# Feed-forward, attention and routed expert layers over sixteen sequences of 256 tokens

A Trainium2 kernel in raw Bass, and a series of changes to it. Each change is traced through the code, then its result is given.

A Python scheduler, `Order`, first lays one list of numbered steps from the estimates in `TAKES`; two `stream` generators carry the feed-forward chunks, and further jobs carry attention and the expert layers. Every engine then walks that same list and emits its own part of each step. Feed-forward matmuls use float32r operands split into a high and a low part, and the weights' low part is multiplied in the later steps only if a flag read at run time is nonzero. Results pass through the eight banks of `PSA`, and `Ring` objects hand out shared slots, such as those of `G` and `XT`, once the steps that last used them are done by the estimates. Order between engines comes mostly from semaphores that each count one engine's part of one kind of step, with waits computed from step numbers.

## The inputs

The reference program's inputs, by name, type and shape:

~~~text
L0_attn_x: float32 [16, 256, 128]
L0_attn_W_theta: float32 [32, 128]
L0_attn_W_phi: float32 [32, 128]
L0_attn_W_g: float32 [128, 128]
L0_ffn_w1_w: float32 [512, 128]
L0_ffn_w1_s: float32 [512]
L0_ffn_w2_w: float32 [512, 128]
L0_ffn_w2_s: float32 [512]
L0_ffn_h1_w: float32 [512, 512]
L0_ffn_h1_s: float32 [512]
L0_ffn_h2_w: float32 [512, 512]
L0_ffn_h2_s: float32 [512]
L0_ffn_w3_w: float32 [128, 512]
L0_ffn_w3_s: float32 [128]
L1_attn_W_Q: float32 [128, 128]
L1_attn_W_K: float32 [128, 128]
L1_attn_W_V: float32 [128, 128]
L1_attn_W_O: float32 [128, 128]
L1_ffn_Wr: float32 [8, 128]
L1_ffn_A: float32 [8, 64, 128]
L1_ffn_Bw: float32 [8, 128, 64]
~~~

## The kernel

This version passes the check below. Parts that the changes do not touch are left out, as marked.

~~~python
from contextlib import ExitStack
from dataclasses import dataclass, field
import numpy as np
import concourse.bass as bass
from concourse import mybir
F32 = mybir.dt.float32
F32R = mybir.dt.float32r
BF16 = mybir.dt.bfloat16
ALU = mybir.AluOpType
ACT = mybir.ActivationFunctionType
AX = mybir.AxisListType.X
NB = 16
S = 256
D = 128
HID = 512
NC = 8
TC = 512
NH = 16
DHEAD = 8
EPS = 1e-5
NEG = -1.0e30
SCALE = float(1.0 / np.sqrt(np.float32(DHEAD)))
PARTS = [(0, 1024), (1024, 3072), (3072, 5632)]
@dataclass
class Step:
# ... lines 26 to 34 left out
    b: int = 0
    b2: int = 0
    i: int = 0
    x: int = 0
    emptied: list = field(default_factory=list)
    emptied2: list = field(default_factory=list)
    given: object = None
    src: object = None
    at: dict = field(default_factory=dict)
    done: float = 0.0
TAKES = {
    "weights": [("V", 3.0)], "scan": [("A", 2.0)], "second_parts": [("V", 0.6)], "flag": [("P", 0.1), ("V", 0.1)],
    "mark": [("P", 1.0)], "stat": [("V", 1.35)], "power": [("G", 1.15)], "scaled": [("V", 0.1)], "norm": [("V", 0.52), ("G", 1.56)], "norm_a": [("A", 1.55)],
    "xtf": [("P", 0.5), ("A", 0.5), ("V", 0.6)], "xta": [("P", 0.5), ("A", 0.5)], "xtp": [("P", 0.5), ("A", 0.5)],
    "up": [("P", 0.97)], "silu": [("A", 0.57)], "mul": [("V", 0.66)], "split": [("A", 0.51), ("V", 0.6)],
    "hid": [("P", 0.96)], "gelu": [("A", 0.69)], "down": [("P", 0.96)], "y": [("A", 0.57)],
    "back": [("P", 0.45), ("V", 0.6)], "theta": [("P", 0.98), ("A", 0.48)], "phi": [("P", 0.51), ("A", 0.35)],
    "pg": [("P", 1.0), ("A", 0.3)], "att0": [("P", 1.07), ("V", 0.6)],
    "table": [("P", 0.9), ("V", 0.6)], "logit": [("P", 0.6), ("V", 1.4)], "tanh": [("A", 0.12)], "gate": [("V", 0.2)],
    "pick": [("G", 3.0)], "expert": [("P", 1.05), ("V", 0.6)], "qk": [("P", 0.95), ("V", 0.6)],
    "turned": [("G", 1.25)], "cast0": [("A", 0.53), ("S", 1.0), ("D", 4.0)], "rest0": [("G", 1.15)],
    "cast1": [("A", 0.53), ("S", 1.0), ("D", 4.0)], "rest1": [("G", 1.15), ("S", 1.0), ("D", 4.0)],
    "reloc": [("S", 2.0), ("D", 6.0)], "value": [("P", 1.1), ("A", 0.52)], "vexp": [("A", 0.31)],
    "ones": [("G", 2.7)], "pass1": [("P", 0.52), ("V", 0.86)], "peak": [("V", 0.6)],
    "max_out": [("P", 0.22), ("V", 0.2), ("S", 1.0), ("D", 2.6)],
    "pass2": [("P", 0.28), ("A", 0.69), ("G", 0.6)], "weigh": [("P", 0.88), ("A", 0.28)],
    "ot_out": [("S", 0.5), ("D", 6.0)], "vl_in": [("S", 0.9), ("D", 4.0)], "recip": [("V", 1.67)],
    "norm_out": [("G", 0.7)], "proj": [("P", 0.72), ("V", 0.34)], "store": [("S", 0.5)],
}
KINDS = {"up": "r", "hid": "r", "down": "r", "pass1": "h", "pass2": "h"}
TABLES = {"silu": "silu", "gelu": "gelu", "pass2": "exp"}
WAKE = 0.15
AHEAD = 0.0
KEPT = 4
QUEUED = 1.5
LEAD = 14
QUEUE = [(0, 0), (0, 1), (0, 2)] + [(p, c - 3 * p) for c in range(3, NC) for p in (0, 1)] + [(1, 5), (1, 6), (1, 7)]
class Ring:
    def __init__(self, ids):
        self.ids, self.i = list(ids), -1
        self.free = {k: [] for k in self.ids}
    def get(self, order):
        while True:
            for k in range(len(self.ids)):
                i = self.ids[(self.i + 1 + k) % len(self.ids)]
                free = self.free[i]
                if free is not None and order.left(free) <= order.clock["P"] + AHEAD:
                    self.i = self.ids.index(i)
                    self.free[i] = None
                    return i, free
            yield
class Order:
# ... lines 87 to 116 left out
    def put(self, name, **k):
        n = self.count.get(name, 0)
        self.count[name] = n + 1
        st = Step(name, n, **k)
        self.steps.append(st)
        src = list(st.src) if isinstance(st.src, (list, tuple)) else [st.src]
        if name in ("hid", "down"):
            src = src[st.x:st.x + 2]
        t = max([s.at["A"] if s.name in ("cast0", "cast1") else s.done for s in src if s is not None] + [self.left(st.emptied), 0.0 if name == "pass2" else self.left(st.emptied2)])
        for eng, us in TAKES[name]:
            if eng == "D":
                t += us
                continue
            if eng == "P":
                kind = KINDS.get(name, "f")
                us += 0.08 * (kind != self.pe)
                self.pe = kind
            if eng == "A" and name in TABLES:
                us += 1.3 * (TABLES[name] != self.table)
                self.table = TABLES[name]
            if eng == "A" and name == "tanh" and self.table == "silu":
                us += 1.3
                self.table = "gelu"
            s0 = max(t, self.clock[eng])
            self.note(eng, s0, s0 + us, name)
            st.at[eng] = self.clock[eng] = s0 + us
            t = st.at[eng] + WAKE
        st.done = t
        return st
    def note(self, eng, a, z, name):
        pass
    def left(self, steps):
        return max([s.at["A"] if s.name == "pass2" else s.at["P"] + 0.5 if s.name == "logit" else s.done
                    for s in steps or []] + [0.0])
    def add(self, prio, job):
        self.jobs.append((prio, len(self.steps), job))
    def run(self):
        while self.jobs:
            n = len(self.steps)
            self.jobs.sort(key=lambda j: (j[0]() if callable(j[0]) else j[0], j[1]))
            for j in list(self.jobs):
                if next(j[2], "end") == "end":
                    self.jobs.remove(j)
                if len(self.steps) > n:
                    break
            else:
                self.clock["P"] += 0.1
                assert self.clock["P"] < 1e4, "no job can go on"
    def until(self, t):
        while self.clock["P"] + AHEAD < t:
            yield
    def single(self):
        while True:
            ok = [b for b in range(6) if self.bank[b] is not None and self.left(self.bank[b]) <= self.clock["P"] + AHEAD]
            if ok:
                b = min(ok, key=lambda b: self.left(self.bank[b]))
                free, self.bank[b] = self.bank[b], None
                return b, free
            yield
    def pair(self, eng):
        while True:
            for b in (4, 2, 0):
                if self.clock[eng] < self.clock["P"] + QUEUED and self.bank[b] is not None and self.bank[b + 1] is not None and self.left(self.bank[b] + self.bank[b + 1]) <= self.clock["P"] + AHEAD:
                    return b
            yield
    def layer_norm(self, kind, c, src):
        i, free = yield from self.lnr.get(self)
        st = self.put("stat", kind=kind, c=c, i=i, emptied=free, src=src)
        yield from self.until(st.done - 0.5)
        st = self.put("power", kind=kind, c=c, i=i, src=st)
        yield from self.until(st.done - 0.3)
        if kind == "n":
            st = self.put("scaled", c=c, i=i, src=st)
        nm = self.put("norm_a" if kind == "n" else "norm", kind=kind, c=c, i=i, src=st)
        yield from self.until(nm.done)
        return i, nm
    def feed(self, s, box):
        p, c = box["ffn"]
        while p and c not in self.l0_done:
            yield
        i, nm = yield from self.layer_norm("f", c, None)
        b, free = yield from self.sr.get(self)
        xt = self.put("xtf", c=c, s=s, i=i, b=b, emptied=free, src=nm)
        self.lnr.free[i] = [xt]
        self.sr.free[b] = [xt]
        box["xt"] = xt
    def next_feed(self, s):
        if not self.queue:
            return None
        box = {"ffn": self.queue.pop(0)}
        self.add(1, self.feed(s, box))
        return box
    def stream(self, s):
        box = self.next_feed(s)
        while box:
            p, c = box["ffn"]
            first = (p, c) == QUEUE[0]
            while "xt" not in box:
                yield
            xt = box["xt"]
            yield from self.until(xt.done)
            parts, last = [], None
            for j in range(4):
                b, free = yield from self.single()
                b2, free2 = yield from self.single()
                g, gfree = yield from self.gr.get(self)
                mm = self.put("up", c=c, j=j, s=s, b=b, b2=b2, emptied=free, emptied2=free2, src=xt)
                si = self.put("silu", c=c, j=j, b=b, i=g, emptied=gfree, src=mm)
                h = self.put("mul", c=c, j=j, b=b2, i=g, src=si)
                self.bank[b], self.bank[b2] = [si], [h]
                if last is not None:
                    parts.append(self.put("split", c=c, j=j - 1, s=s, g=0, i=last.i, src=last))
                    self.gr.free[last.i] = [parts[-1]]
                last = h
                if first and j < 2:
                    self.put("weights", j=1 + j)
                if first and j > 1:
                    self.put("scan", j=j - 2)
            parts.append(self.put("split", c=c, j=3, s=s, g=0, i=h.i, src=h))
            self.gr.free[h.i] = [parts[-1]]
            box = self.next_feed(s)
            for lay in range(2):
                nxt = []
                for j in range(4):
                    b, free = yield from self.single()
                    for x in (0, 2):
                        yield from self.until(parts[x + 1].done)
                        mm = self.put("hid", c=c, j=j, x=x, g=lay, s=s, b=b, emptied=free, src=parts)
                        if not x:
                            yield
                    ge = self.put("gelu", c=c, j=j, g=lay, b=b, src=mm)
                    nxt.append(self.put("split", c=c, j=j, g=1 + lay, s=s, b=b, src=ge))
                    self.bank[b] = [nxt[-1]]
# ... lines 250 to 262 left out
            for x in (0, 2):
                yield from self.until(parts[x + 1].done)
                mm = self.put("down", c=c, s=s, x=x, b=b, emptied=free, src=parts)
                if not x:
                    yield
            self.last_down[s] = mm
            self.bank[b] = None
            self.add(2, self.ending(p, c, b, mm))
        if self.first is None:
            self.first = s
        self.dead.append(mm)
    def ending(self, p, c, b, mm):
        _, free = yield from self.yr.get(self)
        y = self.put("y", c=c, b=b, src=mm, emptied=free)
        self.bank[b] = [y]
        yield from self.until(y.done)
        b, free = yield from self.sr.get(self)
        bk = self.put("back", c=c, b=b, emptied=free, src=y)
        self.sr.free[b] = [bk]
        self.yr.free[0] = [bk]
        self.add(2, self.first_moe(c, bk) if p else self.attn0(c, bk))
    def normed_T(self, kind, c, src):
        yield from self.until(src.done - 0.5)
        i, nm = yield from self.layer_norm(kind, c, src)
        x, xfree = yield from self.xtr.get(self)
        b, free = yield from self.sr.get(self)
        xt = self.put("xta", c=c, i=i, x=x, b=b, emptied=free, emptied2=xfree, src=nm)
        self.lnr.free[i] = [xt]
        self.sr.free[b] = [xt]
        yield from self.until(xt.done)
        return x, xt
    def attn0(self, c, src):
        sr = self.sr
        x, xt = yield from self.normed_T("a", c, src)
        q, qfree = yield from self.l0r.get(self)
        b, free = yield from sr.get(self)
        th = self.put("theta", c=c, x=x, b=b, emptied=free, emptied2=qfree, src=xt)
        sr.free[b] = [th]
        for h in range(2):
            b, free = yield from sr.get(self)
            ph = self.put("phi", c=c, h=h, x=x, b=b, emptied=free, emptied2=qfree, src=xt)
            sr.free[b] = [ph]
        self.xtr.free[x] = [ph]
        yield from self.until(ph.done)
        b, free = yield from sr.get(self)
        mm = self.put("pg", c=c, b=b, emptied=free, emptied2=qfree, src=ph)
        sr.free[b] = [mm]
        yield from self.until(mm.done)
        b, free = yield from sr.get(self)
        o = self.put("att0", c=c, b=b, emptied=free, src=(mm, th))
        self.l0r.free[q] = [o]
        sr.free[b] = [o]
# ... lines 315 to 334 left out
    def first_moe(self, c, src):
        o = yield from self.moe(c, src, "m")
        yield from self.prepare(c, o)
# ... lines 338 to 372 left out
    def opening(self):
        for n in range(KEPT):
            m = 1 if n < 3 else 2
            while len(self.dead) < m:
                yield
            yield from self.until(self.dead[m - 1].done)
            self.qfree[n] = self.vfree[n] = [self.put("ones", i=n, x=m, src=self.dead[m - 1])]
# ... lines 380 to 392 left out
    def lead(self):
        return 5.5 if self.count.get("pass1", 0) < self.count.get("pass2", 0) + LEAD else 6.5
    def peaks(self, u, rl):
        while self.turn["peaks"] != u:
            yield
        yield from self.until(rl.done)
        for i in range(8):
            k = yield from self.pair("V")
            p1 = self.put("pass1", u=u, g=i, src=rl, b=k, emptied=self.bank[k] + self.bank[k + 1])
            self.bank[k] = self.bank[k + 1] = [p1]
            yield
        self.turn["peaks"] += 1
        self.add(3.5, self.maxima(u, p1))
    def maxima(self, u, p1):
        yield from self.until(p1.done - 0.3)
        pk = self.put("peak", u=u, src=p1, emptied=self.hmfree)
        yield from self.until(pk.done)
        b, free = yield from self.sr.get(self)
        mx = self.put("max_out", u=u, b=b, emptied=free, src=pk)
        self.hmfree = [mx]
        self.sr.free[b] = [mx]
        yield from self.until(mx.done)
        self.add(6, self.probs(u, mx))
# ... lines 416 to 440 left out
    def weigh(self, u, g):
        b, free = yield from self.sr.get(self)
        w = self.put("weigh", u=u, g=g, b=b, emptied=free, emptied2=self.otfree[u % 2])
        self.sr.free[b] = [w]
        self.pbfree[2 * g % 4] = self.pbfree[2 * g % 4 + 1] = [w]
        self.last_weigh = w
# ... lines 447 to 468 left out
    def lay(self):
        self.put("weights", j=0)
        self.add(3, self.stream(0))
        self.add(3, self.stream(1))
        self.add(4, self.opening())
        self.run()
class Once:
    def __init__(self, e, seen=None):
        self.e, self.seen = e, dict(seen or {})
    def wait_ge(self, sem, n):
        if n > 0 and self.seen.get(id(sem), 0) < n:
            self.e.wait_ge(sem, n)
            self.seen[id(sem)] = n
def build(nc, I, out):
    order = Order()
    with ExitStack() as ctx:
        def sb(name, shape, dt=F32):
            return ctx.enter_context(nc.sbuf_tensor(name, shape, dt))
        def sem(name):
            return ctx.enter_context(nc.semaphore(name))
        X = sb("X", [128, 32, D])
        IDN = sb("IDN", [128, 128])
        IDB = sb("IDB", [128, 128], BF16)
        IM = sb("IM", [128, 2, 128], BF16)
        MK = sb("MK", [128, 2, 2, 128], BF16)
        SC = sb("SC", [128, 17])
        TH = sb("TH", [128, 32])
        PG = sb("PG", [128, 160])
        WR = sb("WR", [128, 8])
        WQ = sb("WQ", [128, 5, 128])
        WO = sb("WO", [128, 128])
        COS = sb("COS", [128, S])
        SIN = sb("SIN", [128, S])
        MHALF = sb("MHALF", [128, 4])
        ST = sb("ST", [128, 3, 4, 6])
        MV = sb("MV", [128, 3, 4, 2])
        VE = sb("VE", [128, 3, 4])
        RS = sb("RS", [128, 3, 4])
        NR = sb("NR", [128, 3, 4])
        XN = sb("XN", [128, 3, 4, 128])
        XT = sb("XT", [128, 2, TC])
        TOP = sb("TOP", [128, 2, 2, 8])
        WHO = sb("WHO", [128, 2, 2, 8], mybir.dt.uint32)
        DF = sb("DF", [128, 2, 2])
        TT = sb("TT", [128, 2, 2])
        GS = sb("GS", [128, 2, 2, 2])
        PT = sb("PT", [128, 8, 128])
        WT = sb("WT", [128, 2, 128])
        WB = sb("WB", [128, 2, 2, 128])
        FL = sb("FL", [128, 3])
        FS = sb("FS", [128, 4])
        FI = sb("FI", [1, 1], mybir.dt.int32)
        Y = sb("Y", [128, TC])
        THT = sb("THT", [32, TC])
        PH = sb("PH", [128, 4, 160])
        MM = sb("MM", [32, 2, 128])
        XP = sb("XP", [128, 2, TC])
        AE = XT[:, 0, :].rearrange("p (k d) -> p k d", k=4)
        BT = XT[:, 1, :].rearrange("p (k d) -> p k d", k=4)
        MASKS = XP[:, 0, :].rearrange("p (k d) -> p k d", k=4)
        RA = sb("RA", [128, 2, TC])
        MX = sb("MX", [128, 2, 3, NH])
        HM = sb("HM", [128, 2, 2, NH], BF16)
        MT = sb("MT", [32, 2, S], BF16)
        def staged(stack, name, shape, dt=F32):
            return stack.enter_context(nc.sbuf_tensor(name, shape, dt))
# ... lines 535 to 537 left out
        VS = sb("VS", [128, 32, 128])
        CB = sb("CB", [128, 2, 3, TC], BF16)
        first = ExitStack()
        XH, XL, PH_, PL_ = {}, {}, {}, {}
# ... lines 542 to 547 left out
        G = staged(first, "G", [128, 3, TC])
        WH = staged(first, "WH", [128, 5632], F32R)
        WL = staged(first, "WL", [128, 5632], F32R)
        first.close()
        QS, KS, VA = {}, {}, {}
# ... lines 553 to 556 left out
        PB = sb("PB", [128, 4, 3, 2, 128])
        OT = [sb(f"OT{n}", [128, 4, S]) for n in range(2)]
        VC = sb("VC", [128, 2, S])
        LC = sb("LC", [128, 2, S])
        PSA = ctx.enter_context(nc.psum_tensor("PSA", [128, 8, 512], F32))
        DQ = nc.dram_tensor("dq", [NB, 6, 2, 8, 8, S], BF16)
        DKK = nc.dram_tensor("dk", [NB, 6, 2, 8, 8, S], BF16)
        DO = nc.dram_tensor("do", [NB, 4, 32, 4, S], F32)
        s_w = [sem(f"s_w{i}") for i in range(5)]
        s_x = [sem(f"s_x{i}") for i in range(NC)]
        s_dk = [[sem(f"s_dq{c}"), sem(f"s_dk{c}")] for c in range(2)]
        s_qs = [sem(f"s_qs{u}") for u in range(KEPT)]
        s_m = [sem(f"s_m{u}") for u in range(KEPT)]
        s_dv = [sem(f"s_dv{u}") for u in range(2)]
        s_vl = [sem(f"s_vl{u}") for u in range(2)]
        s_out = sem("s_out")
        p_xtf, p_up, p_hid, p_down, p_back = (sem(n) for n in ("p_xtf", "p_up", "p_hid", "p_down", "p_back"))
        p_xta, p_theta, p_phi, p_pg, p_att0 = (sem(n) for n in ("p_xta", "p_theta", "p_phi", "p_pg", "p_att0"))
        p_logit, p_table, p_expert, p_xtp, p_qk = (sem(n) for n in ("p_logit", "p_table", "p_expert", "p_xtp", "p_qk"))
        p_value, p_max, p_pass1, p_pass2, p_weigh = (
            sem(n) for n in ("p_value", "p_max", "p_pass1", "p_pass2", "p_weigh"))
        p_proj, p_flag = sem("p_proj"), sem("p_flag")
        a_xh, a_silu, a_gelu, a_hi, a_y, a_wh = (sem(n) for n in ("a_xh", "a_silu", "a_gelu", "a_hi", "a_y", "a_wh"))
        a_xn, a_xt, a_theta, a_phi, a_pg, a_tanh = (
            sem(n) for n in ("a_xn", "a_xt", "a_theta", "a_phi", "a_pg", "a_tanh"))
        a_xp, a_value, a_vexp, a_prob, a_ot, a_scan, a_cast = (
            sem(n) for n in ("a_xp", "a_value", "a_vexp", "a_prob", "a_ot", "a_scan", "a_cast"))
        v_stat, v_nr, v_xn, v_xl, v_h, v_lo, v_x = (
            sem(n) for n in ("v_stat", "v_nr", "v_xn", "v_xl", "v_h", "v_lo", "v_x"))
        v_wh, v_wl, v_sec, v_flag = (sem(n) for n in ("v_wh", "v_wl", "v_sec", "v_flag"))
        v_top, v_who, v_df, v_gs, v_table = (sem(n) for n in ("v_top", "v_who", "v_df", "v_gs", "v_table"))
        v_turn, v_mx, v_peak, v_mt, v_rc = (sem(n) for n in ("v_turn", "v_mx", "v_peak", "v_mt", "v_rc"))
        g_c, g_rs, g_xn, g_ones, g_wb, g_turn, g_rest, g_sel, g_on = (
            sem(n) for n in ("g_c", "g_rs", "g_xn", "g_ones", "g_wb", "g_turn", "g_rest", "g_sel", "g_on"))
        xin = I["x"].rearrange("b (c p) d -> p (b c) d", p=128)
        xout = out.rearrange("b (c p) d -> p (b c) d", p=128)
        n_w4 = 10 * 16
        n_dk = 6 * 16
        def bank(i):
            return PSA[:, i, :]
        def chunk(c):
            return X[:, 4 * c:4 * c + 4, :].rearrange("p a d -> p (a d)")
        def cut(t, k):
            return t[:, TC * k:TC * k + TC]
# ... lines 601 to 611 left out
        def emptied(w, steps):
            for st in steps:
                m = st.n + 1
                if st.name == "xtf":
                    w.wait_ge(v_xl, m)
                elif st.name == "xta":
                    w.wait_ge(a_xt, m)
                elif st.name == "xtp":
                    w.wait_ge(a_xp, m)
                elif st.name == "silu":
                    w.wait_ge(a_silu, m)
                elif st.name == "mul":
                    w.wait_ge(v_h, m)
                elif st.name == "split":
                    w.wait_ge(v_lo, m)
                elif st.name == "y":
                    w.wait_ge(a_y, m)
                elif st.name in ("back", "att0", "expert", "proj"):
                    w.wait_ge(v_x, nth_x[id(st)])
                elif st.name == "flag":
                    w.wait_ge(v_flag, m)
                elif st.name == "theta":
                    w.wait_ge(a_theta, m)
                elif st.name == "phi":
                    w.wait_ge(a_phi, m)
                elif st.name == "pg":
                    w.wait_ge(a_pg, m)
                elif st.name == "logit":
                    w.wait_ge(v_who, 2 * m)
                elif st.name == "table":
                    w.wait_ge(v_table, m)
                elif st.name == "qk":
                    w.wait_ge(v_turn, m)
                elif st.name == "value":
                    w.wait_ge(a_value, m)
                elif st.name == "max_out":
                    w.wait_ge(v_mt, m)
                elif st.name == "pass1":
                    w.wait_ge(v_mx, m)
                elif st.name == "pass2":
                    w.wait_ge(a_prob, m)
                elif st.name == "weigh":
                    w.wait_ge(a_ot, m)
                else:
                    assert False, st.name
        def wh_done(w, part):
            if part == 0:
                w.wait_ge(v_wh, 1)
            else:
                w.wait_ge(a_wh, part)
        def ffns_dead(w, n):
            for st in order.dead[:n]:
                w.wait_ge(p_down, nth_down[id(st)])
        def tensor(e, w, steps, lo):
            def term(o, col, hi, low, part, first, last):
                e.matmul(o, WH[:, col:col + 128], hi, start=first, stop=False)
                if lo:
                    w.wait_ge(v_wl, part + 1)
                    e.matmul(o, WL[:, col:col + 128], hi, start=False, stop=False)
                return e.matmul(o, WH[:, col:col + 128], low, start=False, stop=last)
            for st in steps:
                n, c, b, u, g = st.n, st.c, st.b, st.u, st.g
                if st.name in ("xtf", "xta", "xtp"):
# ... lines 675 to 683 left out
                    t.then_inc({"xtf": p_xtf, "xta": p_xta, "xtp": p_xtp}[st.name], 1)
                elif st.name == "up":
                    j = st.j
                    w.wait_ge(v_xl, st.src.n + 1)
                    wh_done(w, 0)
                    emptied(w, st.emptied)
                    term(bank(b), 128 * j, XH[st.s][:, :], XL[st.s][:, :], 0, True, True).then_inc(p_up, 1)
                    emptied(w, st.emptied2)
                    term(bank(st.b2), 512 + 128 * j, XH[st.s][:, :], XL[st.s][:, :], 0, True, True).then_inc(p_up, 1)
                elif st.name == "hid":
                    H, L = PH_[st.s, "ab"[g]], PL_[st.s, "ab"[g]]
# ... lines 695 to 702 left out
                elif st.name == "down":
                    H, L = PH_[st.s, "a"], PL_[st.s, "a"]
# ... lines 705 to 716 left out
                elif st.name == "flag":
                    w.wait_ge(v_sec, 2)
                    w.wait_ge(g_c, 1)
                    emptied(w, st.emptied)
                    e.matmul(PSA[0:1, b, 0:1], FL[:, 0:1], FS[:, 3:4], start=True, stop=True).then_inc(p_flag, 1)
                elif st.name == "theta":
                    w.wait_ge(a_xt, st.src.n + 1)
                    w.wait_ge(s_w[4], n_w4)
                    emptied(w, st.emptied)
                    e.matmul(PSA[0:32, b, :], TH[:, :], XT[:, st.x, :], start=True, stop=True).then_inc(p_theta, 1)
                elif st.name == "phi":
                    emptied(w, st.emptied)
                    for j in range(2):
                        k = 2 * st.h + j
                        t = e.matmul(PSA[:, b, 160 * j:160 * j + 160], XT[:, st.x, 128 * k:128 * k + 128], PG[:, :],
                                     start=True, stop=True)
                    t.then_inc(p_phi, 1)
                elif st.name == "pg":
# ... lines 735 to 742 left out
                elif st.name == "att0":
# ... lines 744 to 746 left out
                    for k in range(4):
                        t = e.matmul(PSA[:, b, 128 * k:128 * k + 128], THT[:, 128 * k:128 * k + 128],
                                     MM[:, k // 2, :], start=True, stop=True)
                    t.then_inc(p_att0, 1)
                elif st.name == "logit":
                    w.wait_ge(a_xt, st.src.n + 1)
                    w.wait_ge(s_w[4], n_w4)
                    emptied(w, st.emptied)
                    for h in range(2):
                        t = e.matmul(PSA[:, b, 8 * h:8 * h + 8],
                                     XT[:, st.x, 256 * h:256 * h + 1].to_broadcast([128, 128]), WR[:, :],
                                     start=True, stop=True)
                    t.then_inc(p_logit, 1)
                elif st.name == "table":
                    w.wait_ge(s_w[4], n_w4)
                    emptied(w, st.emptied)
                    for k in range(4):
                        R = slice(64 * st.x, 64 * st.x + 64)
                        t = e.matmul(PSA[:, b, 128 * k:128 * k + 128], AE[R, k, :], BT[R, k, :], start=True, stop=True)
                    t.then_inc(p_table, 1)
                elif st.name == "expert":
                    w.wait_ge(g_wb, 3 * st.src.n + 3)
                    emptied(w, st.emptied)
                    for k in range(4):
                        t = e.matmul(PSA[:, b, 128 * k:128 * k + 128], XT[:, st.x, 128 * k:128 * k + 128],
                                     WB[:, st.i, k // 2, :], start=True, stop=True)
                    t.then_inc(p_expert, 1)
                elif st.name == "qk":
                    w.wait_ge(a_xp, st.src.n + 1)
                    w.wait_ge(s_w[4], n_w4)
                    emptied(w, st.emptied)
                    e.matmul(bank(b), WQ[:, 2 * g + st.j, :], XP[:, st.x, :], start=True, stop=True).then_inc(p_qk, 1)
                elif st.name == "value":
                    emptied(w, st.emptied)
                    for k in range(4):
                        t = e.matmul(PSA[:, b, 128 * k:128 * k + 128], XP[:, st.x, 128 * k:128 * k + 128], WQ[:, 4, :],
                                     start=True, stop=True)
                    t.then_inc(p_value, 1)
                elif st.name == "pass1":
                    K, Q = KS[u % KEPT], QS[u % KEPT]
# ... lines 787 to 789 left out
                    for k in range(2):
                        for h in range(2):
                            e.matmul(PSA[:, b + h, 0:384].rearrange("p (t k) -> p t k", t=3)[:, 0::2, :],
                                     IM[64 * h:64 * h + 64, k, :], MK[64 * h:64 * h + 64, k, :, :], start=(k == 0),
                                     stop=False, skip_group_check=True)
                    for h in range(2):
                        e.matmul(PSA[:, b + h, 0:128], Q[64 * h:64 * h + 48, g, 0:128], K[64 * h:64 * h + 48, g, 0:128],
                                 start=False, stop=False, skip_group_check=True)
                    for h in range(2):
                        t = e.matmul(PSA[:, b + h, 128:384], Q[64 * h:64 * h + 48, g, 128:256],
                                     K[64 * h:64 * h + 48, g, :], start=False, stop=True, skip_group_check=True)
                    t.then_inc(p_pass1, 1)
                elif st.name == "max_out":
                    w.wait_ge(v_peak, 3 * st.src.n + 3)
                    emptied(w, st.emptied)
                    T = PSA[0:32, b, 0:128].bitcast(BF16)
# ... lines 806 to 809 left out
                elif st.name == "pass2":
                    K, Q = KS[u % KEPT], QS[u % KEPT]
                    w.wait_ge(s_m[u % KEPT], 32 * (u // KEPT + 1))
                    emptied(w, st.emptied)
                    for k in range(2):
                        for h in range(2):
                            o = PSA[:, b + h, 0:384].rearrange("p (t q) -> p t q", t=3)
                            t = e.matmul(o[:, 1, :] if k else o[:, 0::2, :],
                                         K[64 * h:64 * h + 50, g, 128 * k:128 * k + 128],
                                         Q[64 * h:64 * h + 50, g, 128 * k:256], start=(k == 0), stop=True,
                                         skip_group_check=True)
                    t.then_inc(p_pass2, 1)
                elif st.name == "weigh":
                    V = VA[u % KEPT]
# ... lines 824 to 826 left out
                    for k in range(2):
                        for v in range(4):
                            P = PB[:, (2 * g + v // 2) % 4, :, v % 2, :]
# ... lines 830 to 832 left out
                elif st.name == "proj":
                    w.wait_ge(g_on, st.src.n + 1)
                    emptied(w, st.emptied)
                    for k in range(2):
                        t = e.matmul(PSA[:, b, 128 * k:128 * k + 128], VC[:, u % 2, 128 * k:128 * k + 128], WO[:, :],
                                     start=True, stop=True)
                    t.then_inc(p_proj, 1)
        def vector(e, w):
            for st in order.steps:
# ... lines 842 to 856 left out
                elif st.name == "scaled":
                    w.wait_ge(g_rs, st.src.n + 1)
                    e.scalar_tensor_tensor(out=NR[:, i, :], in0=MV[:, i, :, 0], scalar=-1.0, in1=RS[:, i, :],
                                           op0=ALU.mult, op1=ALU.mult).then_inc(v_nr, 1)
                elif st.name == "norm":
                    w.wait_ge(g_rs, st.src.n + 1)
# ... lines 863 to 896 left out
                    w.wait_ge(s_w[1 + st.j], 16)
                    if st.j == 0:
                        e.tensor_copy(WH[:, a:z], W5[:, a:z]).then_inc(v_wh, 1)
                    wh_done(w, st.j)
                    e.tensor_tensor(WL[:, a:z], W5[:, a:z], WH[:, a:z], ALU.subtract).then_inc(v_wl, 1)
                elif st.name == "second_parts":
                    w.wait_ge(a_scan, 3)
                    e.tensor_scalar(FS[:, 0:3], FL[:, :], 0.0, None, ALU.not_equal).then_inc(v_sec, 1)
                    w.wait_ge(v_sec, 1)
                    e.tensor_reduce(FL[:, 0:1], FS[:, 0:3], AX, ALU.max).then_inc(v_sec, 1)
                elif st.name == "flag":
                    w.wait_ge(p_flag, 1)
                    e.tensor_copy(FI[:, :], PSA[0:1, b, 0:1]).then_inc(v_flag, 1)
                elif st.name == "table":
                    w.wait_ge(p_table, n + 1)
                    e.tensor_tensor(PT[:, st.x::2, :], PSA[:, b, :].rearrange("p (k d) -> p k d", k=4),
                                    IDN[:, :].rearrange("p (o d) -> p o d", o=1).to_broadcast([128, 4, 128]),
                                    ALU.add).then_inc(v_table, 1)
                elif st.name == "logit":
                    w.wait_ge(p_logit, n + 1)
                    for s in st.emptied2:
                        w.wait_ge(p_expert, s.n + 1)
                    for h in range(2):
                        e.max(TOP[:, i, h, :], PSA[:, b, 8 * h:8 * h + 8]).then_inc(v_top, 1)
                    for h in range(2):
                        w.wait_ge(v_top, 2 * n + h + 1)
                        e.max_index(WHO[:, i, h, :], TOP[:, i, h, :], PSA[:, b, 8 * h:8 * h + 8]).then_inc(v_who, 1)
                    e.tensor_tensor(DF[:, i, :], TOP[:, i, :, 0], TOP[:, i, :, 1], ALU.subtract).then_inc(v_df, 1)
                elif st.name == "gate":
                    w.wait_ge(a_tanh, st.src.n + 1)
                    e.tensor_scalar(GS[:, i, :, 0], TT[:, i, :], 0.25, 0.25, ALU.mult, ALU.add)
                    e.tensor_scalar(GS[:, i, :, 1], TT[:, i, :], -0.25, 0.25, ALU.mult, ALU.add).then_inc(v_gs, 1)
                elif st.name == "qk":
# ... lines 930 to 932 left out
                    T = (COS, SIN)[st.j][:, :].rearrange("p (o s) -> p o s", o=1).to_broadcast([128, 2, S])
                    e.tensor_tensor(RA[:, st.j, :].rearrange("p (h s) -> p h s", h=2),
                                    bank(b).rearrange("p (h s) -> p h s", h=2), T, ALU.mult).then_inc(v_turn, 1)
                elif st.name == "pass1":
                    w.wait_ge(p_pass1, n + 1)
                    e.tensor_reduce(MX[:, u % 2, :, :].rearrange("p t (l g) -> p l t g", l=2)[:, :, :, g],
                                    PSA[:, b:b + 2, 0:384].rearrange("p l (t k) -> p l t k", t=3), AX,
                                    ALU.max).then_inc(v_mx, 1)
                elif st.name == "peak":
                    M = MX[:, u % 2, :, :]
# ... lines 943 to 948 left out
                    w.wait_ge(v_peak, 3 * n + 2)
                    e.scalar_tensor_tensor(out=HM[:, :, 1, :], in0=M[:, 0:2, :], scalar=-1.0, in1=HM[:, :, 0, :],
                                           op0=ALU.mult, op1=ALU.subtract).then_inc(v_peak, 1)
                elif st.name == "max_out":
                    w.wait_ge(p_max, n + 1)
                    if u >= 2:
                        w.wait_ge(s_m[(u - 2) % KEPT], 32 * ((u - 2) // KEPT + 1))
                    e.tensor_copy(MT[:, u % 2, :], PSA[0:32, b, 0:128].bitcast(BF16)).then_inc(v_mt, 1)
                elif st.name == "recip":
                    w.wait_ge(s_vl[u % 2], 32 * (u // 2 + 1))
                    e.reciprocal(LC[:, u % 2, :], LC[:, u % 2, :]).then_inc(v_rc, 1)
        def scalar(e, w):
            for st in order.steps:
                n, c, b, i, u, g = st.n, st.c, st.b, st.i, st.u, st.g
                if st.name == "norm_a":
                    w.wait_ge(v_nr, st.src.n + 1)
                    for j in range(4):
                        t = e.activation(XN[:, i, j, :], X[:, 4 * c + j, :], ACT.Identity, bias=NR[:, i, j:j + 1],
                                         scale=RS[:, i, j:j + 1])
                    t.then_inc(a_xn, 1)
                elif st.name == "xtf":
                    w.wait_ge(p_xtf, n + 1)
                    e.activation(XH[st.s][:, :], bank(b), ACT.Copy).then_inc(a_xh, 1)
                elif st.name == "silu":
                    w.wait_ge(p_up, 2 * n + 1)
                    w.wait_ge(s_w[0], 32)
                    for s in st.emptied:
                        w.wait_ge(v_lo, s.n + 1)
                    e.activation(G[:, i, :], bank(b), ACT.Silu, scale=SC[:, st.j:st.j + 1]).then_inc(a_silu, 1)
                elif st.name == "gelu":
                    w.wait_ge(p_hid, n + 1)
# ... lines 980 to 1001 left out
                elif st.name == "xta":
                    w.wait_ge(p_xta, n + 1)
                    w.wait_ge(p_table, 2)
                    for s in st.emptied2:
                        w.wait_ge({"phi": p_phi, "expert": p_expert}[s.name], s.n + 1)
                    e.activation(XT[:, st.x, :], bank(b), ACT.Copy).then_inc(a_xt, 1)
                elif st.name == "theta":
                    w.wait_ge(p_theta, n + 1)
                    for s in st.emptied2:
                        w.wait_ge(p_att0, s.n + 1)
                    e.activation(THT[:, :], PSA[0:32, b, :], ACT.Copy).then_inc(a_theta, 1)
# ... lines 1013 to 1023 left out
                elif st.name == "xtp":
                    w.wait_ge(p_xtp, n + 1)
                    w.wait_ge(g_c, 4)
                    for s in st.emptied2:
                        w.wait_ge(p_value, s.n + 1)
                    e.activation(XP[:, st.x, :], bank(b), ACT.Copy).then_inc(a_xp, 1)
# ... lines 1030 to 1051 left out
                elif st.name == "pass2":
                    w.wait_ge(p_pass2, n + 1)
                    ffns_dead(w, 2)
                    for s in st.emptied2:
                        w.wait_ge(p_weigh, s.n + 1)
                    e.activation(PB[:, n % 4, :, :, :].rearrange("p t l q -> p l t q"),
# ... lines 1058 to 1065 left out
        def gpsimd(e, w):
            e.memset(FS[:, 3:4], 1.0).then_inc(g_c, 1)
            e.memset(MHALF[:, :], -0.5).then_inc(g_c, 1)
            for st in order.steps:
# ... lines 1070 to 1116 left out
                elif st.name == "pass2":
                    P = PB[:, n % 4, 0:2, :, :].rearrange("p t l q -> p (t l) q")
# ... lines 1119 to 1124 left out
        def sync(e, w):
# ... lines 1126 to 1139 left out
            places = ((slice(0, 3), slice(3, 6, 2), slice(4, 5)), (slice(2, 5), slice(0, 6, 5), slice(1, 2)))
            def spread(st, part):
                for h in range(2):
                    to = (DQ, DKK)[st.g][2 * st.c + h, places[st.g][part]].rearrange("t l w g s -> (l w g) t s")
                    m = to.shape[1]
                    e.dma_start(to, CB[:, st.g, part, S * h:S * h + S].rearrange("p (o s) -> p o s", o=1).to_broadcast(
                        [128, m, S])).then_inc(s_dk[st.c % 2][st.g], 16)
            for st in order.steps:
# ... lines 1148 to 1183 left out
                elif st.name == "store":
                    w.wait_ge(v_x, ages[id(st)])
                    e.dma_start(xout[:, 4 * c:4 * c + 4, :], X[:, 4 * c:4 * c + 4, :]).then_inc(s_out, 16)
            w.wait_ge(s_out, 16 * NC)
        block = ctx.enter_context(nc.Block())
        split = next(i for i, st in enumerate(order.steps) if st.name == "mark")
        @block.sync
        def _(e):
            sync(e, Once(e))
        @block.tensor
        def _(e):
            w = Once(e)
            tensor(e, w, order.steps[:split], True)
            w.wait_ge(v_flag, 1)
            some = e.value_load(FI[0:1, 0:1], min_val=0, max_val=128)
            with e.If(some > 0):
                tensor(e, Once(e, w.seen), order.steps[split:], True)
            with e.Else():
                tensor(e, Once(e, w.seen), order.steps[split:], False)
        @block.vector
        def _(e):
            vector(e, Once(e))
        @block.scalar
        def _(e):
            scalar(e, Once(e))
        @block.gpsimd
        def _(e):
            gpsimd(e, Once(e))
def kernel(**inputs):
# ... lines 1213 to 1215 left out
    T = lambda a: np.ascontiguousarray(a.T)
    def rows(a):
        return np.ascontiguousarray(a.reshape(-1, 128, a.shape[1]).transpose(1, 0, 2).reshape(128, -1))
# ... lines 1219 to 1245 left out
    I = {k: nc.dram_tensor(f"in_{k}", v.shape, mybir.dt.from_np(v.dtype), kind="ExternalInput").ap()
         for k, v in arrays.items()}
    out = nc.dram_tensor("out_0", (NB, S, D), F32, kind="ExternalOutput").ap()
# ... lines 1249 to 1252 left out
~~~

## The check

Each version is built for the chip and then run in the instruction-level simulator with its race detector on. The run must end, and the outputs must be finite and agree with the reference within bounds. A version can fail by a data race (a PSUM bank conflict among them), a semaphore race, a deadlock, NaN or inf, wrong values, a read of memory that it has not written, or a refusal by the build. The simulator fills memory that was never written with NaN and refuses most reads of bytes that still belong to an earlier tile.

## Change 1, to the kernel above

~~~diff
--- before.py
+++ after.py
@@ -961,7 +961,7 @@
             for st in order.steps:
                 n, c, b, i, u, g = st.n, st.c, st.b, st.i, st.u, st.g
                 if st.name == "norm_a":
-                    w.wait_ge(v_nr, st.src.n + 1)
+                    w.wait_ge(v_nr, n + 1)
                     for j in range(4):
                         t = e.activation(XN[:, i, j, :], X[:, 4 * c + j, :], ACT.Identity, bias=NR[:, i, j:j + 1],
                                          scale=RS[:, i, j:j + 1])
~~~

The change makes the scalar engine's "norm_a" step count its wait on `v_nr` by its own number instead of by the number of its source step. Two things are to be checked: whether every "norm_a" has the same number as the "scaled" step that is its source, and whether `v_nr` at `n + 1` covers the write of `NR[:, i, :]` that the activation reads.

`put` numbers a step by `n = self.count.get(name, 0)`, one counter for each name. In `layer_norm`, kind "n" puts "scaled" by `st = self.put("scaled", c=c, i=i, src=st)` and then "norm_a" with `src=st`. No `yield` stands between the two, and `run` changes generators only at a `yield`, so no other layer norm comes between them. The same condition on `kind` selects both, so the counters rise in pairs from 0. Every "norm_a" therefore has `n` equal to `st.src.n`.

On the vector engine a "scaled" step is one `scalar_tensor_tensor` that writes `NR[:, i, :]` and ends in `.then_inc(v_nr, 1)`. That queue is strict FIFO and the increment comes with completion, so `v_nr` at `n + 1` means that "scaled" steps 0 to `n` have finished, the source included, with the same `i`. "scaled" itself waits on `g_rs` before it reads `RS[:, i, :]`, so the activation's scale is in place as well. The threshold is the same number as in the kernel it starts from.

Verdict: it passes the check.

Result: the version passed the check.

## Change 2, to the kernel above

~~~diff
--- before.py
+++ after.py
@@ -219,8 +219,8 @@
             for j in range(4):
                 b, free = yield from self.single()
                 b2, free2 = yield from self.single()
+                mm = self.put("up", c=c, j=j, s=s, b=b, b2=b2, emptied=free, emptied2=free2, src=xt)
                 g, gfree = yield from self.gr.get(self)
-                mm = self.put("up", c=c, j=j, s=s, b=b, b2=b2, emptied=free, emptied2=free2, src=xt)
                 si = self.put("silu", c=c, j=j, b=b, i=g, emptied=gfree, src=mm)
                 h = self.put("mul", c=c, j=j, b=b2, i=g, src=si)
                 self.bank[b], self.bank[b2] = [si], [h]
@@ -761,8 +761,8 @@
                     w.wait_ge(s_w[4], n_w4)
                     emptied(w, st.emptied)
                     for k in range(4):
-                        R = slice(64 * st.x, 64 * st.x + 64)
-                        t = e.matmul(PSA[:, b, 128 * k:128 * k + 128], AE[R, k, :], BT[R, k, :], start=True, stop=True)
+                        R, m = slice(64 * (k % 2), 64 * (k % 2) + 64), 2 * st.x + k // 2
+                        t = e.matmul(PSA[:, b, 128 * k:128 * k + 128], AE[R, m, :], BT[R, m, :], start=True, stop=True)
                     t.then_inc(p_table, 1)
                 elif st.name == "expert":
                     w.wait_ge(g_wb, 3 * st.src.n + 3)
@@ -909,7 +909,7 @@
                     e.tensor_copy(FI[:, :], PSA[0:1, b, 0:1]).then_inc(v_flag, 1)
                 elif st.name == "table":
                     w.wait_ge(p_table, n + 1)
-                    e.tensor_tensor(PT[:, st.x::2, :], PSA[:, b, :].rearrange("p (k d) -> p k d", k=4),
+                    e.tensor_tensor(PT[:, 4 * st.x:4 * st.x + 4, :], PSA[:, b, :].rearrange("p (k d) -> p k d", k=4),
                                     IDN[:, :].rearrange("p (o d) -> p o d", o=1).to_broadcast([128, 4, 128]),
                                     ALU.add).then_inc(v_table, 1)
                 elif st.name == "logit":
~~~

The change puts "up" before the wait for a `G` slot, regroups the partition halves and blocks of `AE` and `BT` in the "table" matmuls, and writes `PT` contiguously. Two things are to be checked: whether each slot of `PT` receives the product of its own expert, and whether the n-th "silu" and "mul" read the banks of the n-th "up" that their `p_up` counts stand for.

The kernel files half `st.x` of block `k` under slot `2 * k + st.x`, so half `h` of block `m` belongs in slot `2 * m + h`. With `h` as `k % 2` and `m` as `2 * st.x + k // 2`, that is `4 * st.x + k`, the slot now written. Every slot receives its own expert.

"up" now stands before `yield from self.gr.get(self)`, so the other stream's "up" and "silu" can come between one stream's pair, and the count `2 * n + 1` then stands for another bank. This fault needs a stream held up for a `G` slot, and all slots start empty.

The "table" step fails in any laid order, and both of its steps come early, since every "xta" waits for `p_table` at 2. Its matmuls `k = 0` and `k = 1` have stationary operands at partitions 0 to 63 and 64 to 127. These are different row tiles, which the array runs concurrently. Both write all 128 partitions of bank `b`, with no wait between them. The Trainium skill's page "PSUM — Partial Sum Buffer" says that different row tiles cannot access one bank at once.

Verdict: it fails with a data race.

Result: the version failed with a data race.

~~~text
PsumBankConflict: PSUM bank conflict (core 0): PE WRITE(PSA) and the earlier PE WRITE(PSA) both use PSUM bank 7, partitions 0-31, and nothing orders them: the earlier instruction is PE instruction #100 and engine PE is only synchronized with PE instructions through #99. PSUM collision: two Tensor Engine matmuls from different row tiles (stationary operands at SBUF partitions 0 and 64, tiling mode 64x128) write the same PSUM bank quadrant (partitions 0-127 and 0-127) without ordering. The PE array runs different row tiles of one tiling mode concurrently; on trn2 this is NRT error 1004 (PSUM_COLLISION) at 4 or more fp32 columns per matmul and silently wrong sums at 1-2 columns. Order the two with a semaphore wait, or put them on different banks. (neuron-cc's scheduler fences such pairs, in a pass concourse does not run; Tile serializes the accesses to each PSUM bank.)
[cut]
~~~

## Change 3, to the kernel above

~~~diff
--- before.py
+++ after.py
@@ -761,8 +761,8 @@
                     w.wait_ge(s_w[4], n_w4)
                     emptied(w, st.emptied)
                     for k in range(4):
-                        R = slice(64 * st.x, 64 * st.x + 64)
-                        t = e.matmul(PSA[:, b, 128 * k:128 * k + 128], AE[R, k, :], BT[R, k, :], start=True, stop=True)
+                        R, m = slice(64 * (k % 2), 64 * (k % 2) + 64), 2 * st.x + k // 2
+                        t = e.matmul(PSA[:, b, 128 * k:128 * k + 128], AE[R, m, :], BT[R, m, :], start=True, stop=True)
                     t.then_inc(p_table, 1)
                 elif st.name == "expert":
                     w.wait_ge(g_wb, 3 * st.src.n + 3)
~~~

The change makes the four matmuls of a "table" step alternate between the partition halves of `AE` and `BT` and take blocks `2 * st.x + k // 2`. Two things are to be checked: whether column block `k` of the bank holds the expert whose slot `PT[:, st.x::2, :]` gives it, and whether matmuls on different partition halves may write one bank in succession.

In the kernel, half `st.x` of block `k` goes to slot `2 * k + st.x`, so half `h` of block `m` belongs in slot `2 * m + h`. Column block `k` now holds half `k % 2` of block `2 * st.x + k // 2`, which belongs in slot `4 * st.x + k`. `PT[:, st.x::2, :]` still stores it in `2 * k + st.x`. The two agree only at slots 0 and 7, so six tables are misplaced. That is a fault of values, which shows only when the outputs are compared.

The matmul of `k = 0` has its operands on partitions 0 to 63 and that of `k = 1` on 64 to 127, and both write bank `b` on all 128 output partitions. Only the last carries `then_inc`, and no wait stands between them. "pass1" sends its halves to `b + h`, two banks. Here the second matmul races the first, before any output exists.

Verdict: it fails with a data race.

Result: the version failed with a data race.

~~~text
PsumBankConflict: PSUM bank conflict (core 0): PE WRITE(PSA) and the earlier PE WRITE(PSA) both use PSUM bank 7, partitions 0-31, and nothing orders them: the earlier instruction is PE instruction #94 and engine PE is only synchronized with PE instructions through #93. PSUM collision: two Tensor Engine matmuls from different row tiles (stationary operands at SBUF partitions 0 and 64, tiling mode 64x128) write the same PSUM bank quadrant (partitions 0-127 and 0-127) without ordering. The PE array runs different row tiles of one tiling mode concurrently; on trn2 this is NRT error 1004 (PSUM_COLLISION) at 4 or more fp32 columns per matmul and silently wrong sums at 1-2 columns. Order the two with a semaphore wait, or put them on different banks. (neuron-cc's scheduler fences such pairs, in a pass concourse does not run; Tile serializes the accesses to each PSUM bank.)
[cut]
~~~
